# A change to a kernel

A Trainium2 kernel in raw Bass. Each change is traced through the code before it is run; then its result is given, and at the end why.

## The inputs

From the reference program:

~~~python
kernel_name = 'mk_gnn_resnorm_d4_gnn_r8_53d14e'
~~~

The reference program's inputs, by name, type and shape:

~~~text
x: float32 [12500, 64]
src: int32 [200000]
dst: int32 [200000]
edge_attr_32: float32 [200000, 32]
edge_type_32: int32 [200000]
L0_gnn_W1_l: float32 [64, 64]
L0_gnn_b1: float32 [64]
L0_gnn_W1_r: float32 [64, 64]
L0_gnn_W2_l: float32 [64, 64]
L0_gnn_b2: float32 [64]
L0_gnn_W2_r: float32 [64, 64]
L2_gnn_relation_emb: float32 [32, 64]
L2_gnn_W: float32 [128, 64]
L3_gnn_W1: float32 [96, 64]
L3_gnn_b1: float32 [64]
L3_gnn_W2: float32 [64, 64]
L3_gnn_b2: float32 [64]
~~~

## The kernel

This version passes the check below. Parts that the changes do not touch are left out, as marked.

~~~python
from contextlib import ExitStack
import concourse.bass as bass
from concourse import mybir
ALU = mybir.AluOpType
ACT = mybir.ActivationFunctionType
AX = mybir.AxisListType.X
F32 = mybir.dt.float32
I32 = mybir.dt.int32
BF16 = mybir.dt.bfloat16
P = 128
NODES = 12500
EDGES = 200000
D = 64
EA = 32
REL = 32
# ... lines 16 to 18 left out
G = 7
J = 1568
JG = J // G
T = (P * J + 99 * (P - 1)) // P
TG = T // G
# ... lines 24 to 30 left out
assert T == 1666 and T % (2 * G) == 0 and J % (2 * G) == 0
assert J < PACK and J * (PACK + 1) < 1 << 24 and PAIRS % UP == 0
class Chain:
    def __init__(self, eng, sem):
        self.eng, self.sem, self.n, self.loop = eng, sem, 0, 0
    def inc(self, ins):
        ins.then_inc(self.sem, 1)
        self.n += 1
        return self.n
    def wait_for(self, n):
        self.eng.wait_ge(self.sem, self.loop + n)
    def wait(self):
        self.eng.wait_ge(self.sem, self.loop + self.n)
    def link(self, ins):
        self.inc(ins)
# ... lines 46 to 52 left out
def build(nc, A, out):
    with ExitStack() as ctx:
        def sb(name, shape, dt=F32):
            return ctx.enter_context(nc.sbuf_tensor(name, shape, dt))
        def sem(name):
            return ctx.enter_context(nc.semaphore(name))
        def dram(name, shape, dt=F32):
            return nc.dram_tensor(name, shape, dt, kind="Internal").ap()
        NA = NB * D
        nodes12 = sb("nodes12", [P, 2 * NA])
        nodes = [sb("nodes0", [P, NA]), nodes12[:, 0:NA], nodes12[:, NA:2 * NA], sb("nodes3", [P, NB * (D + 1)]),
                 sb("nodes4", [P, NA])]
        far = {o: sb(f"far_{o}", [P, T], I32) for o in "ds"}
        loc = {o: sb(f"loc_{o}", [P, T]) for o in "ds"}
        rel = sb("rel", [P, T])
        tblk_sb = sb("tblk", [33, TG * 8], I32)
        tblk = {"d": tblk_sb[0:1, :], "s": tblk_sb[32:33, :]}
        ident = sb("ident", [P, P])
        ident16 = sb("ident16", [P, P], BF16)
        before = sb("before", [P, P])
        ones = sb("ones", [P, P])
        iota_n = sb("iota_n", [P, P])
        small = sb("small", [P, 8])
        cnt = sb("cnt", [P, NB])
        base = sb("base", [P, NB])
        counts2 = sb("counts2", [P, PAIRS])
        pair_no = sb("pair_no", [P, UP])
        S = [sb(f"S{h}", [P, G * P]) for h in range(2)]
        ST = [sb(f"ST{h}", [P, G * P]) for h in range(2)]
        M = [sb(f"M{h}", [P, G * 96]) for h in range(2)]
        GP = G * P
        ST16 = [ST[k // 2][:].bitcast(BF16)[:, (k % 2) * GP:(k % 2 + 1) * GP] for k in range(4)]
        def slots(array):
            s16 = [array[:, 2 * GP:4 * GP].bitcast(BF16)[:, k * GP:(k + 1) * GP] for k in range(4)]
            return [S[0][:], S[1][:], array[:, 0:GP], array[:, GP:2 * GP]], s16, array[:, 4 * GP:NA]
        M2 = [sb(f"M2{h}", [P, G * 65]) for h in range(2)]
        nidx = [sb(f"nidx{h}", [P, G], I32) for h in range(4)]
        ps = [ctx.enter_context(nc.psum_tensor(f"ps{i}", [P, 512], F32)) for i in range(8)]
        rec_d = dram("rec_d", [P * T, 2 + EA])
        rec_s = dram("rec_s", [P * T, 3])
# ... lines 93 to 110 left out
        def pool_wait(pool, s, v):
            pool.wait_ge(s, v)
            pool.sem_inc(s_nop, 1)
        with nc.Block() as block:
            @block.gpsimd
            def _(pool):
                nc.gpsimd.iota(iota_n[:], pattern=[[1, P]], base=0, channel_multiplier=0,
                               allow_small_or_imprecise_dtypes=True).then_inc(s_const, 1)
                nc.gpsimd.memset(ident[:], 0.0).then_inc(s_const, 1)
# ... lines 120 to 122 left out
                nc.gpsimd.affine_select(out=ident[:], in_=ident[:], compare_op=ALU.not_equal, fill=1.0,
# ... lines 124 to 136 left out
        def rank(o):
            W, PW, rec = width[o], pay_width[o], recs[o]
            near_in, far_in = (A["dst"], A["src"]) if o == "d" else (A["src"], A["dst"])
            nearI, farI, relI = view(0, 0).bitcast(I32), view(0, 1).bitcast(I32), view(0, 2).bitcast(I32)
            pair, mask, scan, pos = view(1, 0), view(1, 1), view(1, 2), view(1, 3)
            weight, first, odd = view(0, 0), view(0, 1), view(0, 2)
            packed, low, high, step_up = (S[1][:, 64 * k:64 * k + PAIRS] for k in range(4))
# ... lines 144 to 146 left out
            iota_t = cmp = nodes[2][:, 2 * J:2 * J + T]
# ... lines 148 to 165 left out
            def pool(pl):
                pl.wait_ge(s_v, v0 + 1)
                nc.gpsimd.iota(iota_t, pattern=[[1, T]], base=0, channel_multiplier=0,
                               allow_small_or_imprecise_dtypes=True).then_inc(s_pe, 1)
            def vector(dve):
# ... lines 171 to 185 left out
                c.inc(nc.vector.tensor_scalar(weight, odd, PACK - 1.0, 1.0, ALU.mult, ALU.add))
# ... lines 187 to 190 left out
                c.link(nc.vector.scalar_tensor_tensor(out=scan, in0=scan, scalar=float(NB), in1=mask,
                                                      op0=ALU.mult, op1=ALU.add))
# ... lines 193 to 195 left out
                c.link(nc.vector.tensor_copy(pair_no[:], iota_n[:, 0:UP]))
                with dve.Fori(0, PAIRS // UP, 1) as i:
                    c.enter(i, 5 * UP + 1)
                    for j in range(UP):
# ... lines 200 to 202 left out
                        c.link(nc.vector.tensor_tensor_scan(scan, ones[:, 0:1].to_broadcast([P, J]), mask, zero,
                                                            ALU.mult, ALU.add))
                        c.inc(nc.vector.tensor_scalar(counts2[:, bass.ds(i * UP + j, 1)], scan[:, J - 1:J], 0.0, None,
                                                      ALU.add))
                        c.link(nc.vector.scalar_tensor_tensor(out=mask, in0=pair, scalar=number, in1=scan,
                                                              op0=ALU.is_equal, op1=ALU.mult))
                        c.link(nc.vector.tensor_tensor(pos, pos, mask, ALU.add))
                    c.link(nc.vector.tensor_scalar(pair_no[:], pair_no[:], float(UP), None, ALU.add))
# ... lines 211 to 221 left out
                c.link(nc.vector.tensor_scalar(totI, ps[0][0:NB, 0:1], float(P - 1), None, ALU.add))
# ... lines 223 to 228 left out
                c.link(nc.vector.tensor_scalar(S[0][0:NB, 0:NB], ident[0:NB, 0:NB], small[0:NB, 4:5], float(P),
# ... lines 230 to 232 left out
                c.inc(nc.vector.tensor_scalar(base[:], ps[2][:, 0:NB], -1.0, None, ALU.add))
                for q in range(7):
                    row = tblk[o].rearrange("p (g w) -> p g w", w=8)[:, 34 * q:34 * q + 34, 0:G]
                    src = ps[3 + q // 2][0:1, (q % 2) * 256:(q % 2) * 256 + 238].rearrange("p (g w) -> p g w", w=G)
                    c.inc(nc.vector.tensor_scalar(row, src, -1.0, None, ALU.add))
# ... lines 238 to 244 left out
                c.inc(nc.vector.tensor_tensor(pos, scan, mask, ALU.add))
# ... lines 246 to 248 left out
                c.link(nc.vector.tensor_copy(pair_no[:], iota_n[:, 0:UP]))
                with dve.Fori(0, PAIRS // UP, 1) as i:
                    c.enter(i, 3 * UP + 1)
                    for j in range(UP):
                        q = bass.ds(i * UP + j, 1)
                        c.link(nc.vector.tensor_scalar(first, odd, step_up[:, q], low[:, q], ALU.mult, ALU.add))
                        c.link(nc.vector.scalar_tensor_tensor(out=mask, in0=pair, scalar=pair_no[:, j:j + 1], in1=first,
                                                              op0=ALU.is_equal, op1=ALU.mult))
                        c.link(nc.vector.tensor_tensor(pos, pos, mask, ALU.add))
                    c.link(nc.vector.tensor_scalar(pair_no[:], pair_no[:], float(UP), None, ALU.add))
# ... lines 259 to 264 left out
                c.link(nc.vector.scalar_tensor_tensor(out=scan, in0=mask, scalar=float(T), in1=scan,
                                                      op0=ALU.mult, op1=ALU.add))
                c.link(nc.vector.tensor_copy(posI, scan))
                vn[0] = c.n
            def tensor(pe):
# ... lines 270 to 276 left out
                nc.tensor.matmul(ps[2][:, 0:NB], ones[0:NB, :], S[0][0:NB, 0:NB], start=True, stop=False)
                nc.tensor.matmul(ps[2][:, 0:NB], before[:], cnt[:], start=False, stop=True)
                for q in range(7):
                    last = nc.tensor.matmul(ps[3 + q // 2][0:1, (q % 2) * 256:(q % 2) * 256 + 238],
                                            ones[0:NB, 0:1], cmp[0:NB, 238 * q:238 * q + 238],
                                            start=True, stop=True)
                last.then_inc(s_pe, 1)
# ... lines 284 to 287 left out
        def scatter(o):
# ... lines 289 to 296 left out
            def sync(sp):
                ea_v = A["ea"].rearrange("(p j) w -> p (j w)", p=P)
                def load(i, h, first):
                    if not first:
                        sp.wait_ge(s_st[h], st0 + i)
                    sp.dma_start(M[h][:, 0:G * EA], ea_v[:, bass.ds((2 * i + h) * (G * EA), G * EA)]
# ... lines 303 to 305 left out
                with sp.Fori(1, TR, 1) as i:
                    for h in range(2):
                        load(i, h, False)
            def scalar(act):
                def stage_group(i, h, first):
                    if not first:
                        act.wait_ge(s_scat[h], sc0 + i * (16 * G))
                    g = 2 * i + h
                    nc.scalar.copy(nidx[h][:], posI[:, bass.ds(g * G, G)]).then_inc(s_ac[h], 1)
                    nc.scalar.copy(stage[h][:, :, 0:PW], pay[:, bass.ds(g * G, G), :]).then_inc(s_ac[h], 1)
                    if o == "d":
                        act.wait_ge(s_ea[h], ea0 + 16 * i + 16)
                        nc.scalar.copy(stage[h][:, :, 2:W], eabuf[h]).then_inc(s_ac[h], 1)
                    act.wait_ge(s_ac[h], ac0 + NC * i + NC)
                    act.sem_inc(s_st[h], 1)
                for h in range(2):
                    stage_group(0, h, True)
                with act.Fori(1, TR, 1) as i:
                    for h in range(2):
                        stage_group(i, h, False)
            def pool(pl):
                with pl.Fori(0, TR, 1) as i:
# ... lines 328 to 339 left out
        def readback_d():
            W, CT = width["d"], 49
            trips = T // CT // 2
            buf = [nodes[1][:, h * CT * W:(h + 1) * CT * W] for h in range(2)]
            rv = rec_d.rearrange("(p t) w -> p (t w)", p=P)
            def sync(sp):
                def load(i, h, first):
                    if not first:
                        sp.wait_ge(s_cp[h], i * 2)
                    sp.dma_start(buf[h], rv[:, bass.ds((2 * i + h) * (CT * W), CT * W)]).then_inc(s_rd[h], 16)
                for h in range(2):
                    load(0, h, True)
                with sp.Fori(1, trips, 1) as i:
                    for h in range(2):
                        load(i, h, False)
            def vector(dve):
                with dve.Fori(0, trips, 1) as i:
                    for h in range(2):
                        dve.wait_ge(s_rd[h], 16 * i + 16)
                        col = bass.ds((2 * i + h) * CT, CT)
                        records = buf[h].rearrange("p (t w) -> p t w", w=W)
                        rows = buf[h].bitcast(I32).rearrange("p (t w) -> p t w", w=W)[:, :, 0]
                        nc.vector.tensor_copy(far["d"][:, col], rows).then_inc(s_cp[h], 1)
                        nc.vector.tensor_copy(loc["d"][:, col], records[:, :, 1]).then_inc(s_cp[h], 1)
            return sync, vector
# ... lines 365 to 373 stand in the diff
        rcnt = cnt
        nv = [sb(f"nv{i}", [P, NB]) for i in range(3)]
        dinv = sb("dinv", [P, NB])
        s_lc, s_lt, s_la, s_lm, s_lo = (sem(n) for n in ("s_lc", "s_lt", "s_la", "s_lm", "s_lo"))
# ... lines 378 to 448 stand in the diff
                @block.vector
                def _(dve):
                    c = Chain(dve, s_v)
                    c.n = vn[0]
                    f(c)
                    vn[0] = c.n
        def bc(v):
            return v[:, :].unsqueeze(2).to_broadcast([P, NB, D])
        s_sq = sem("s_sq")
        sq_n = [0]
        def root(v, r):
            with nc.Block() as block:
# ... lines 461 to 464 left out
                def _(dve):
# ... lines 466 to 471 left out
                    c.link(nc.vector.tensor_tensor(r[:], r[:], nv[2][:], ALU.add))
# ... lines 473 to 475 left out
        def layernorm(a, b, dst):
            def moments(c):
                c.link(nc.vector.tensor_reduce(nv[0][:], a, AX, ALU.add))
# ... lines 479 to 481 left out
                c.link(nc.vector.tensor_reduce(nv[0][:], b, AX, ALU.add))
                c.link(nc.vector.tensor_scalar(nv[0][:], nv[0][:], 1.0 / D, EPS_LN, ALU.mult, ALU.add))
            def scale(c):
                c.link(nc.vector.reciprocal(nv[1][:], nv[1][:]))
                c.link(nc.vector.tensor_tensor(dst, a, bc(nv[1]), ALU.mult))
# ... lines 487 to 489 left out
        def l2norm(a, b, dst):
            def squares(c):
                c.link(nc.vector.tensor_tensor(b, a, a, ALU.mult))
                c.link(nc.vector.tensor_reduce(nv[0][:], b, AX, ALU.add))
            def scale(c):
                c.link(nc.vector.tensor_scalar(nv[1][:], nv[1][:], EPS_L2, None, ALU.max))
                c.link(nc.vector.reciprocal(nv[1][:], nv[1][:]))
                c.link(nc.vector.tensor_tensor(dst, a, bc(nv[1]), ALU.mult))
# ... lines 498 to 500 left out
        def store_table(tab, parts):
            with nc.Block() as block:
                @block.sync
                def _(sp):
                    tv = tab.rearrange("(p b) w -> p b w", p=P)
                    for src, lo, hi in parts:
                        sp.dma_start(tv[:, :, lo:hi], src).then_inc(s_dma, 16)
                    sp.wait_ge(s_dma, dma_n[0] + 16 * len(parts))
            dma_n[0] += 16 * len(parts)
        s_ix = [sem(f"s_ix{h}") for h in range(2)]
        ga = [[sem(f"s_ga{n}_{h}") for h in range(2)] for n in range(5)]
        s_oh, s_grp, s_acc, s_add = sem("s_oh"), sem("s_grp"), sem("s_acc"), sem("s_add")
        n_ix, n_pass, n_g, n_acc = [0], [0], [0], [0]
        R = TG // 2
        iota_b = iota_n[:, :].unsqueeze(1).to_broadcast([P, G, P])
        def tile_blocks(engine, o, g):
            return nc.values_load_multi_w_load_instructions(
                tblk[o][:, bass.ds(g * 8, G)], engines=[engine], min_val=0, max_val=NB - 1,
                skip_runtime_bounds_check_because="a tile's block is a count of buckets minus one")[1]
        def stage_indices(act, o, i, h, first):
            g = 2 * i + h
            if not first:
                act.wait_ge(s_grp, n_g[0] + 2 * i + h - 1)
            nc.scalar.copy(nidx[h][:], far[o][:, bass.ds(g * G, G)]).then_inc(s_ix[h], 1)
        def gather_rows(pool, s_ga, tab, i, h, stride, w):
            pool_wait(pool, s_ix[h], n_ix[0] + i + 1)
            for k in range(G):
                pool.indirect_dma_start(M[h][:, k * stride:k * stride + w], None, tab[:, :],
                                        bass.IndirectOffsetOnAxis(nidx[h][:, k:k + 1], 0)).then_inc(s_ga[h], 16)
        def onehot(dve, o, i, h, first):
            g = 2 * i + h
            if not first:
                dve.wait_ge(s_grp, n_g[0] + 2 * i + h - 1)
            near = loc[o][:, bass.ds(g * G, G)].unsqueeze(2).to_broadcast([P, G, P])
            nc.vector.tensor_tensor(S[h][:].rearrange("p (g n) -> p g n", g=G), iota_b, near,
                                    ALU.is_equal).then_inc(s_oh, 1)
        def add_tiles(dve, o, i, h, bank):
# ... lines 538 to 540 left out
            for k in range(G):
                a = acc[:, bass.ds(blk[k], 1), :]
                nc.vector.tensor_tensor(a, a, bank[:, k * 65:(k + 1) * 65].unsqueeze(1), ALU.add).then_inc(s_add, 1)
                dve.wait_ge(s_add, (n_acc[0] + g) * G + k + 1)
            dve.sem_inc(s_acc, 1)
        def seg_pass(o, tab, first_steps=None):
            s_ga = ga[n_pass[0]]
            with nc.Block() as block:
                @block.scalar
                def _(act):
                    for h in range(2):
                        stage_indices(act, o, 0, h, True)
                    with act.Fori(1, R, 1) as i:
# ... lines 554 to 556 left out
                def _(pool):
                    with pool.Fori(0, R, 1) as i:
                        for h in range(2):
                            gather_rows(pool, s_ga, tab, i, h, 65, D)
                    for h in range(2):
                        pool.wait_ge(s_ga[h], 16 * G * R)
                @block.vector
                def _(dve):
# ... lines 565 to 573 left out
                    with dve.Fori(1, R, 1) as i:
# ... lines 575 to 578 left out
                    add_tiles(dve, o, R - 1, 1, ps[1])
                @block.tensor
                def _(pe):
                    def group(i, h, first):
                        g = 2 * i + h
                        pe.wait_ge(s_oh, n_g[0] + g + 1)
                        if not first:
                            pe.wait_ge(s_acc, n_acc[0] + g - 1)
                        pe.wait_ge(s_ga[h], 16 * G * (i + 1))
                        for k in range(G):
                            last = nc.tensor.matmul(ps[h][:, k * 65:(k + 1) * 65], S[h][:, k * P:(k + 1) * P],
                                                    M[h][:, k * 65:(k + 1) * 65], start=True, stop=True)
                        last.then_inc(s_grp, 1)
                    for h in range(2):
                        group(0, h, True)
                    with pe.Fori(1, R, 1) as i:
                        for h in range(2):
                            group(i, h, False)
            n_ix[0] += R
# ... lines 598 to 641 left out
            block.gpsimd(scat_pool)
            block.vector(read_vector)
        dma_n[0] += loads + 16
        sorted_s = nodes[2][:, 0:T * 3]
        with nc.Block() as block:
            @block.sync
            def _(sp):
                sp.dma_start(sorted_s, rec_s.rearrange("(p t) w -> p (t w)", p=P)).then_inc(s_dma, 16)
            @block.vector
            def _(dve):
                c = Chain(dve, s_v)
                c.n = vn[0]
                clear_acc(c)
                ones_column(c)
                dve.wait_ge(s_dma, dma_n[0] + 16)
                records = sorted_s.rearrange("p (t w) -> p t w", w=3)
                c.inc(nc.vector.tensor_copy(far["s"][:, :],
                                            sorted_s.bitcast(I32).rearrange("p (t w) -> p t w", w=3)[:, :, 0]))
                c.inc(nc.vector.tensor_copy(loc["s"][:, :], records[:, :, 1]))
                c.inc(nc.vector.tensor_copy(rel[:, :], records[:, :, 2]))
                c.wait()
                vn[0] = c.n
        dma_n[0] += 16
        seg_pass("d", table[0])
# ... lines 666 to 677 left out
        vector_steps(lambda c: c.link(nc.vector.tensor_tensor(Y, Y, X, ALU.add)))
# ... lines 679 to 683 left out
        for layer in range(3):
            store_table(table[layer % 2], [(Z, 0, D)])
            def l1_sum(c):
                if layer == 0:
                    c.inc(nc.vector.tensor_copy(Y, X))
                else:
                    c.inc(nc.vector.tensor_tensor(Y, Y, H, ALU.add))
                clear_acc(c)
            seg_pass("s", table[layer % 2], l1_sum)
            def l1_step(c):
                c.link(nc.vector.tensor_tensor(acc[:, :, 0:D], acc[:, :, 0:D], bc(dinv), ALU.mult))
                c.link(nc.vector.tensor_tensor(H, acc[:, :, 0:D], H, ALU.add))
            vector_steps(l1_step)
            l2norm(H, Z, H)
            if layer < 2:
                vector_steps(lambda c: c.link(nc.vector.tensor_tensor(Z, H, bc(dinv), ALU.mult)))
        def l1_end(c):
            c.link(nc.vector.tensor_tensor(Y, Y, H, ALU.add))
            c.link(nc.vector.scalar_tensor_tensor(out=Y, in0=Y, scalar=0.25, in1=X, op0=ALU.mult, op1=ALU.add))
        vector_steps(l1_end)
        layernorm(Y, H, X)
# ... lines 705 to 711 stand in the diff
        run = [sb(f"run{h}", [P, G + 1]) for h in range(2)]
        fac = [sb(f"fac{h}", [P, G]) for h in range(4)]
        fresh = far["d"][:].bitcast(F32)
        s_at = {n: sem("s_at_" + n) for n in ("st", "stc", "p", "mask", "v", "vt", "max", "me", "arg", "ex", "w", "agg",
                                              "fac", "own", "acc", "s32", "out")}
        n_at = [0, 0]
        SL = 4
        ga4 = [[sem(f"s_gb{n}_{h}") for h in range(SL)] for n in range(2)]
        s_ix4 = [sem(f"s_iy{h}") for h in range(SL)]
        def need(eng, s, v):
            if not isinstance(v, int) or v > 0:
                eng.wait_ge(s, v)
        def schedule(eng, step, extra, enter=None, leave=None):
            PEEL = SL + 2
            for t in range(PEEL):
                step(t, t % SL, t // SL)
            LOOPS = (TG - PEEL) // SL - 1
            with eng.Fori(0, LOOPS, 1) as i:
                if enter:
                    enter(i)
                for u in range(SL):
                    step(i * SL + (PEEL + u), (PEEL + u) % SL, i + (PEEL + u) // SL)
            if leave:
                leave(LOOPS)
            for t in range(PEEL + SL * LOOPS, TG + extra):
                step(t, t % SL, t // SL)
        def there(t, lo=0, hi=TG):
            return not isinstance(t, int) or lo <= t < hi
        def attention_pass(hop, tab, P3):
# ... lines 741 to 748 left out
            with nc.Block() as block:
                @block.gpsimd
                def _(pool):
                    def step(t, u, turn):
                        pool_wait(pool, s_ix4[u], ix0[u] + turn + 1)
                        for k in range(G):
                            pool.indirect_dma_start(M4[u][:, k * 96:(k + 1) * 96], None, tab[:, :],
                                                    bass.IndirectOffsetOnAxis(nidx[u][:, k:k + 1], 0)
                                                    ).then_inc(s_ga[u], 16)
                    schedule(pool, step, 0)
# ... lines 759 to 761 left out
                def _(act):
                    def stage(g, u):
                        need(act, q["w"], b0 + g - SL + 1 if not isinstance(g, int) or g >= SL else 0)
                        nc.scalar.copy(nidx[u][:], far["s"][:, bass.ds(g * G, G)]).then_inc(s_ix4[u], 1)
                    def step(t, u, turn):
                        w = (u + 1) % SL
                        v = (u + 2) % SL
                        x = (u + 3) % SL
                        if there(t + 1):
                            act.wait_ge(q["st"], b0 + t + 2)
                            nc.scalar.copy(ST16[w], turned).then_inc(q["stc"], 1)
                            act.wait_ge(s_oh, n_g[0] + t + 2)
                            if there(t - 1):
                                act.wait_ge(q["vt"], b0 + t)
                            nc.scalar.activation(V[w % 2], S16[w], ACT.Copy, bias=-BIG,
                                                 scale=BIG).then_inc(q["mask"], 1)
                        if there(t - 2):
                            act.wait_ge(q["max"], b0 + t - 1)
                            nc.scalar.activation(fac[v][:], fac[v][:], ACT.Exp).then_inc(q["fac"], 1)
                            act.wait_ge(q["arg"], b0 + t - 1)
                            if there(t - 4):
                                act.wait_ge(s_grp, n_g[0] + t - 3)
                            Wv = M2[v % 2][:, 0:G * 65].rearrange("p (g w) -> p g w", w=65)
                            nc.scalar.activation(Wv[:, :, D], sc[v][:], ACT.Exp).then_inc(q["ex"], 1)
                            act.wait_ge(q["ex"], b0 + t - 1)
                        if there(t - 5):
                            g = t - 5
                            blk = tile_blocks(mybir.EngineType.Activation, "s", g)
                            act.wait_ge(q["acc"], b0 + g + 1)
                        for k in range(G):
                            if there(t - 2):
                                ins = nc.scalar.activation(Wv[:, k, 0:D], M4[v][:, k * 96:k * 96 + D], ACT.Copy,
                                                           scale=Wv[:, k, D:D + 1])
                                if k == G - 1:
                                    ins.then_inc(q["w"], 1)
                            if there(t - 5):
                                need(act, q["out"], (b0 + g) * G + k)
                                nc.scalar.copy(acc[:, bass.ds(blk[k], 1), :],
                                               sums[x % 2][:, k + 1:k + 2, :]).then_inc(q["out"], 1)
                        if there(t + 1):
                            if there(t - 3):
                                act.wait_ge(s_grp, n_g[0] + t - 2)
                            nc.scalar.copy(S4[w], S16[w]).then_inc(q["s32"], 1)
                        if there(t - 2) and there(t + 2):
                            stage(t + 2, v)
                    def stage_first(act):
                        act.wait_ge(q["st"], b0 + 1)
                        nc.scalar.copy(ST16[0], turned).then_inc(q["stc"], 1)
                        act.wait_ge(s_oh, n_g[0] + 1)
                        nc.scalar.activation(V[0], S16[0], ACT.Copy, bias=-BIG, scale=BIG).then_inc(q["mask"], 1)
                        nc.scalar.copy(S4[0], S16[0]).then_inc(q["s32"], 1)
# ... lines 813 to 815 left out
                    schedule(act, step, 5)
                @block.tensor
                def _(pe):
                    def turn_onehots(g, u):
                        pe.wait_ge(s_oh, n_g[0] + g + 1)
                        need(pe, q["stc"], b0 + g)
                        for k in range(G):
                            last = nc.tensor.transpose(turned[:, k * P:(k + 1) * P],
                                                       S16[u][:, k * P:(k + 1) * P], ident16[:])
                        last.then_inc(q["st"], 1)
                    def near_part(g, u):
# ... lines 827 to 830 left out
                        for k in range(G):
                            for j in range(3):
                                last = nc.tensor.matmul(ps[4 + u % 2][:, k * REL:(k + 1) * REL],
                                                        ST16[u][:, k * P:(k + 1) * P],
                                                        P3[:, bass.ds(blk[k], 1), j * REL:(j + 1) * REL],
                                                        start=(j == 0), stop=(j == 2))
                        last.then_inc(q["p"], 1)
                    def step(t, u, turn):
                        v, w = (u + 3) % SL, (u + 1) % SL
                        if there(t + 1):
                            turn_onehots(t + 1, w)
                        if there(t - 3):
                            x = (u + 1) % SL
                            pe.wait_ge(q["w"], b0 + t - 2)
                            pe.wait_ge(q["s32"], b0 + t - 2)
                            if there(t - 5):
                                pe.wait_ge(q["acc"], b0 + t - 4)
                            for k in range(G):
                                last = nc.tensor.matmul(ps[6 + x % 2][:, k * 65:(k + 1) * 65],
                                                        S4[x][:, k * P:(k + 1) * P],
                                                        M2[x % 2][:, k * 65:(k + 1) * 65], start=True, stop=True)
                            last.then_inc(s_grp, 1)
                        if there(t + 1):
                            near_part(t + 1, w)
                        if there(t - 1):
                            pe.wait_ge(q["max"], b0 + t)
                            for k in range(G):
                                for j in range(3):
                                    last = nc.tensor.matmul(ps[4 + v % 2][:, 256 + k:257 + k],
                                                            ST16[v][:, k * P:(k + 1) * P],
                                                            run3[v % 2][:, j, k:k + 1], start=(j == 0), stop=(j == 2))
                            last.then_inc(q["me"], 1)
                        if there(t):
                            pe.wait_ge(q["v"], b0 + t + 1)
                            for k in range(G):
                                last = nc.tensor.transpose(ps[2 + k // 4][:, (k % 4) * P:(k % 4 + 1) * P],
                                                           V[u % 2][:, k * P:(k + 1) * P], ident[:])
                            last.then_inc(q["vt"], 1)
                    turn_onehots(0, 0)
                    near_part(0, 0)
                    schedule(pe, step, 3)
                @block.vector
                def _(dve):
                    c = Chain(dve, q["own"])
                    c.n = own0
                    def onehot4(g, u):
# ... lines 877 to 879 left out
                        near = loc["s"][:, bass.ds(g * G, G)].unsqueeze(2).to_broadcast([P, G, P])
                        nc.vector.tensor_tensor(S16[u].rearrange("p (g n) -> p g n", g=G), iota_b, near,
# ... lines 882 to 888 left out
                    def step(t, u, turn):
# ... lines 890 to 894 left out
                        def tile_sum(k):
                            if there(a):
                                c.wait_for(sum_at[0])
                                sum_at[0] = c.inc(nc.vector.scalar_tensor_tensor(
                                    out=R1[:, k + 1, :], in0=R1[:, k, :], scalar=fac[ua][:, k:k + 1],
                                    in1=ps[6 + ua % 2][:, k * 65:(k + 1) * 65], op0=ALU.mult, op1=ALU.add))
                        R0, R1 = sums[1 - ua % 2], sums[ua % 2]
# ... lines 902 to 905 left out
                        if there(m):
                            new, old = run[um % 2], run[1 - um % 2]
                            fr = fresh[:, bass.ds(m * G, G)]
# ... lines 909 to 917 left out
                            max_at = c.inc(nc.vector.tensor_tensor_scan(top, fr, mt[:], new[:, 0:1], ALU.add, ALU.max))
# ... lines 919 to 922 left out
                        if there(m):
                            c.wait_for(max_at)
                            c.inc(nc.vector.tensor_tensor(fac[um][:], new[:, 0:G], fr, ALU.add))
# ... lines 926 to 940 left out
                        if there(t):
# ... lines 942 to 945 left out
                            c.inc(nc.vector.tensor_tensor(tv, iota_n[:, 0:REL].unsqueeze(1).to_broadcast(one),
                                                          rel[:, bass.ds(t * G, G)].unsqueeze(2).to_broadcast(one),
                                                          ALU.is_equal))
                        tile_sum(4)
                        if there(t):
                            dve.wait_ge(s_ga[u], 16 * G * (turn + 1))
                            dve.wait_ge(q["p"], b0 + t + 1)
                            uv_at = c.inc(nc.vector.tensor_tensor(
                                uv, Mv[:, :, D:D + REL],
                                ps[4 + u % 2][:, 0:G * REL].rearrange("p (g r) -> p g r", r=REL), ALU.add))
# ... lines 956 to 960 left out
                        if there(t):
# ... lines 962 to 965 left out
                            c.inc(nc.vector.tensor_reduce(s1[:], uv, AX, ALU.add))
                        c.wait()
                        if there(a):
                            dve.sem_inc(q["acc"], 1)
                        if there(t):
# ... lines 971 to 974 left out
                            nc.vector.tensor_tensor(Vv, Vv, s1[:].unsqueeze(2).to_broadcast([P, G, P]),
                                                    ALU.add).then_inc(q["v"], 1)
# ... lines 977 to 981 left out
                    schedule(dve, step, 4, lambda i: c.enter(i, steps), lambda n: c.leave(n))
# ... lines 983 to 985 left out
        V2 = sb("V2", [P, G * REL])
# ... lines 987 to 1005 left out
        def l2_start(c):
            c.inc(nc.vector.tensor_copy(ident16[:], ident[:]))
            c.inc(nc.vector.tensor_copy(Y, X))
            c.inc(nc.vector.tensor_copy(H, X))
            row = nodes[4][0:1, 0:T]
            c.link(nc.vector.tensor_copy(row.rearrange("p (g w) -> p g w", w=G),
                                         tblk["s"].rearrange("p (g w) -> p g w", w=8)[:, :, 0:G]))
            c.link(nc.vector.tensor_tensor(nodes[4][0:1, T + 1:2 * T], row[:, 1:T], row[:, 0:T - 1], ALU.not_equal))
            c.link(nc.vector.memset(nodes[4][0:1, T:T + 1], 1.0))
        vector_steps(l2_start)
        with nc.Block() as block:
            CH = 476
            @block.tensor
            def _(pe):
                for n, k in enumerate(range(0, T, CH)):
                    w = min(CH, T - k)
                    nc.tensor.matmul(ps[n][:, 0:w], ones[0:1, :], nodes[4][0:1, T + k:T + k + w], start=True,
                                     stop=True).then_inc(s_pe, 1)
            @block.vector
            def _(dve):
                for n, k in enumerate(range(0, T, CH)):
                    w = min(CH, T - k)
# ... lines 1028 to 1030 left out
        for hop in range(2):
# ... lines 1032 to 1034 left out
            def hop_start(c):
# ... lines 1036 to 1040 left out
                c.inc(nc.vector.memset(sums[1], 0.0))
# ... lines 1042 to 1044 left out
            def hop_sum(c):
# ... lines 1046 to 1048 left out
                c.link(nc.vector.tensor_tensor(Y, Y, Z, ALU.add))
            vector_steps(hop_sum)
            l2norm(Y, Z, Y)
            vector_steps(lambda c: c.link(nc.vector.scalar_tensor_tensor(out=H, in0=H, scalar=0.5, in1=Y, op0=ALU.mult,
                                                                         op1=ALU.add)))
# ... lines 1054 to 1059 left out
        vector_steps(lambda c: c.link(nc.vector.tensor_tensor(Y, X, H, ALU.add)))
# ... lines 1061 to 1063 left out
        hT = [V0[0:D + 1, :], work[0:D + 1, 0:GP]]
        w_ea = sb("w_ea", [KE, D])
        w_ea3 = [sb(f"w_ea3_{j}", [KE, D], BF16) for j in range(3)]
# ... lines 1067 to 1069 left out
        def edge_mlp_pass(U3):
# ... lines 1071 to 1080 left out
            UW = 3 * D // 2
# ... lines 1082 to 1088 left out
            with nc.Block() as block:
                @block.sync
                def _(sp):
                    def step(t, u, turn):
                        if there(t - SL):
                            sp.wait_ge(q["split"], t - SL + 1)
                        sp.dma_start(eb[u], rv[:, bass.ds(t * EW, EW)]).then_inc(s_eb[u], 16)
                    for t in range(4):
                        step(t, t, 0)
                    with sp.Fori(1, TG // SL, 1) as i:
                        for u in range(SL):
                            step(i * SL + u, u, i)
                    for t in range(TG // SL * SL, TG):
                        step(t, t % SL, t // SL)
                @block.vector
                def _(dve):
                    c = Chain(dve, q["own"])
                    def one_hots(g, u):
# ... lines 1107 to 1109 left out
                        near = loc["d"][:, bass.ds(g * G, G)].unsqueeze(2).to_broadcast([P, G, P])
                        nc.vector.tensor_tensor(S16[u].rearrange("p (g n) -> p g n", g=G), iota_b, near,
                                                ALU.is_equal).then_inc(s_oh, 1)
                    def split(g, u, turn):
                        dve.wait_ge(s_eb[u], 16 * (turn + 1))
# ... lines 1115 to 1123 left out
                    def accumulate(g, u):
                        blk = tile_blocks(mybir.EngineType.DVE, "d", g)
                        dve.wait_ge(s_grp, g0 + g + 1)
                        for k in range(G):
                            a = acc[:, bass.ds(blk[k], 1), :]
                            c.link(nc.vector.tensor_tensor(a, a, ps[6 + u % 2][:, k * 65:(k + 1) * 65].unsqueeze(1),
                                                           ALU.add))
                        dve.sem_inc(s_acc, 1)
                    def step(t, u, turn):
                        w = (u + 1) % SL
                        if there(t + 1):
                            one_hots(t + 1, w)
                            split(t + 1, w, turn + (u + 1) // SL)
                        if there(t - 3):
                            accumulate(t - 3, w)
# ... lines 1139 to 1143 left out
                def _(act):
                    def copies(g, u):
                        blk = tile_blocks(mybir.EngineType.Activation, "d", g)
                        if there(g - 2):
                            act.wait_ge(q["h"], g - 1)
                            act.sem_inc(q["run"], 1)
                        for k in range(G):
                            ins = nc.scalar.copy(uc[u % 2][:, k * UW:(k + 1) * UW].unsqueeze(1),
                                                 U3w[:, bass.ds(blk[k], 1), :])
                        ins.then_inc(q["uc"], 1)
                        act.wait_ge(q["st"], g + 1)
                        nc.scalar.copy(ST16[u], turned).then_inc(q["et"], 1)
                        nc.scalar.copy(eT[u % 2], e_turned).then_inc(q["et"], 1)
                        if there(g - SL):
                            act.wait_ge(s_grp, g0 + g - SL + 1)
                        nc.scalar.copy(S4[u], S16[u]).then_inc(q["s32"], 1)
                    def step(t, u, turn):
                        w, v = (u + 1) % SL, (u + 3) % SL
                        if there(t + 1):
                            copies(t + 1, w)
                        if there(t):
                            act.wait_ge(q["h"], t + 1)
                            if there(t - 2):
                                act.wait_ge(q["m"], t - 1)
                            nc.scalar.activation(hT[u % 2][0:D, 0:512], ps[2][0:D, 0:512],
                                                 ACT.Relu).then_inc(q["hc"], 1)
                            nc.scalar.activation(hT[u % 2][0:D, 512:GP], ps[3][0:D, 0:GP - 512],
                                                 ACT.Relu).then_inc(q["hc"], 1)
                        if there(t - 1):
                            act.wait_ge(q["m"], t)
                            if there(t - 3):
                                act.wait_ge(s_grp, g0 + t - 2)
                            nc.scalar.activation(M2[v % 2][:, 0:G * 65].rearrange("p (g w) -> p g w", w=65)[:, :, 0:D],
                                                 ps[4][:, 0:G * D].rearrange("p (g w) -> p g w", w=D),
                                                 ACT.Relu).then_inc(q["mc"], 1)
# ... lines 1179 to 1181 left out
                def _(pe):
                    def turn_over(g, u):
# ... lines 1184 to 1189 left out
                        for k in range(G):
                            last = nc.tensor.transpose(e_turned[:, k * P:(k + 1) * P], e16[u % 2][:, k, :], ident16[:])
                        last.then_inc(q["st"], 1)
                    def step(t, u, turn):
                        w, v, x = (u + 1) % SL, (u + 3) % SL, (u + 2) % SL
                        if there(t + 1):
                            turn_over(t + 1, w)
                        if there(t):
                            pe.wait_ge(q["et"], 2 * (t + 1))
                            pe.wait_ge(q["uc"], t + 1)
                            if there(t - 1):
                                pe.wait_ge(q["hc"], 2 * t)
                            for k in range(G):
                                o_ap = ps[2 + k // 4][0:D, (k % 4) * P:(k % 4 + 1) * P]
                                for j in range(3):
                                    nc.tensor.matmul(o_ap, uc16[u % 2][:, k, j * D:(j + 1) * D],
                                                     ST16[u][:, k * P:(k + 1) * P], start=(j == 0), stop=False)
                                for j in range(3):
                                    last = nc.tensor.matmul(o_ap, w_ea3[j][:], eT[u % 2][:, k * P:(k + 1) * P],
                                                            start=False, stop=(j == 2))
                            last.then_inc(q["h"], 1)
                        if there(t - 1):
                            pe.wait_ge(q["hc"], 2 * t)
                            if there(t - 2):
                                pe.wait_ge(q["mc"], t - 1)
                            for k in range(G):
                                last = nc.tensor.matmul(ps[4][:, k * D:(k + 1) * D], hT[v % 2][:, k * P:(k + 1) * P],
                                                        wts["w3c"][:], start=True, stop=True)
                            last.then_inc(q["m"], 1)
                        if there(t - 2):
                            pe.wait_ge(q["mc"], t - 1)
                            pe.wait_ge(q["s32"], t - 1)
                            if there(t - 4):
                                pe.wait_ge(s_acc, n_acc[0] + t - 3)
                            for k in range(G):
                                last = nc.tensor.matmul(ps[6 + x % 2][:, k * 65:(k + 1) * 65],
                                                        S4[x][:, k * P:(k + 1) * P],
                                                        M2[x % 2][:, k * 65:(k + 1) * 65], start=True, stop=True)
                            last.then_inc(s_grp, 1)
# ... lines 1229 to 1299 left out
~~~

## The check

Each version is built for the chip and then run in the instruction-level simulator with its race detector on. The run must end, and the outputs must be finite and agree with the reference within bounds. A version can fail by a data race, a semaphore race, a deadlock, NaN or inf, wrong values, a read of memory that it has not written, or a refusal by the build. The simulator fills memory that was never written with NaN and refuses most reads of bytes that still belong to an earlier tile.

## Change 1, to the kernel above

~~~diff
--- before.py
+++ after.py
@@ -365,9 +365,8 @@
         acc = nodes[3][:, 0:NB * (D + 1)].rearrange("p (b w) -> p b w", w=D + 1)
         X, H, Y, Z = (nodes[i][:, 0:NA].rearrange("p (b w) -> p b w", w=D) for i in (0, 1, 2, 4))
         work = sb("work", [P, 2 * 8 * (D + 1)])
-        ct_words, ctT_words = work[:, 0:8 * (D + 1)], work[:, 8 * (D + 1):]
-        ct = ct_words[:, 0:4 * P].rearrange("p (b w) -> p b w", w=P)
-        ctT = ctT_words[:, 0:4 * P]
+        ct = [S[h][:, 0:4 * P].rearrange("p (b w) -> p b w", w=P) for h in range(2)]
+        ctT = [ST[h][:, 0:4 * P] for h in range(2)]
         wts = {n: sb(f"w_{n}", list(A[n].shape)) for n in ("w0a", "w0b", "w3a", "w3c", "WT", "relT")}
         bias = {n: sb(f"b_{n}", [P, D]) for n in ("b0a", "b0b", "b3a")}
         pq_w = sb("pq_w", [D, 2 * REL])
@@ -378,71 +377,82 @@
         lin_n = [0]
         def node_linear(inA, scale, inB, w, bias_ap, relu, dst):
             K = P if inB is not None else D
-            base_n = lin_n[0]
+            n0 = lin_n[0]
             R = NB // 4
+            def exists(i):
+                return not isinstance(i, int) or 0 <= i < R
+            def pieces(eng, step):
+                for i in range(2):
+                    step(i, i)
+                with eng.Fori(1, R // 2 - 1, 1) as r:
+                    for h in range(2):
+                        step(2 * r + h, h)
+                for i in range(R - 3, R):
+                    step(i, i % 2)
             with nc.Block() as block:
                 @block.vector
                 def _(dve):
-                    def gather_cat(i, first):
-                        if not first:
-                            dve.wait_ge(s_lt, base_n + i)
+                    def inputs(i, h):
+                        if exists(i - 2):
+                            dve.wait_ge(s_lt, n0 + i - 1)
                         b4 = bass.ds(i * 4, 4)
                         if scale is None:
-                            a = nc.vector.tensor_copy(ct[:, :, 0:D], inA[:, b4, 0:D])
+                            a = nc.vector.tensor_copy(ct[h][:, :, 0:D], inA[:, b4, 0:D])
                         else:
-                            a = nc.vector.tensor_tensor(ct[:, :, 0:D], inA[:, b4, 0:D],
+                            a = nc.vector.tensor_tensor(ct[h][:, :, 0:D], inA[:, b4, 0:D],
                                                         scale[:, b4].unsqueeze(2).to_broadcast([P, 4, D]), ALU.mult)
                         a.then_inc(s_lc, 1)
                         if inB is not None:
-                            nc.vector.tensor_copy(ct[:, :, D:P], inB[:, b4, 0:D]).then_inc(s_lc, 1)
+                            nc.vector.tensor_copy(ct[h][:, :, D:P], inB[:, b4, 0:D]).then_inc(s_lc, 1)
                         else:
                             dve.sem_inc(s_lc, 1)
-                    gather_cat(0, True)
-                    def finish(i):
-                        dve.wait_ge(s_lm, base_n + i + 1)
+                    def step(i, h):
+                        if exists(i + 2):
+                            inputs(i + 2, h)
+                        dve.wait_ge(s_lm, n0 + i + 1)
                         b4 = bass.ds(i * 4, 4)
-                        src = ps[2][:, 0:4 * D].rearrange("p (b w) -> p b w", w=D)
+                        src = ps[2 + h][:, 0:4 * D].rearrange("p (b w) -> p b w", w=D)
                         if bias_ap is not None:
-                            ins = nc.vector.tensor_tensor(dst[:, b4, :], src, bias_ap.unsqueeze(1).to_broadcast([P, 4, D]), ALU.add)
+                            ins = nc.vector.tensor_tensor(dst[:, b4, :], src,
+                                                          bias_ap.unsqueeze(1).to_broadcast([P, 4, D]), ALU.add)
                         else:
                             ins = nc.vector.tensor_copy(dst[:, b4, :], src)
                         ins.then_inc(s_lo, 1)
-                    with dve.Fori(1, R, 1) as i:
-                        gather_cat(i, False)
-                        finish(i - 1)
-                    finish(R - 1)
+                    inputs(0, 0)
+                    inputs(1, 1)
+                    pieces(dve, step)
                     if relu:
-                        dve.wait_ge(s_lo, base_n + R)
+                        dve.wait_ge(s_lo, n0 + R)
                         nc.vector.tensor_scalar(dst[:, :, :], dst[:, :, :], 0.0, None, ALU.max)
                 @block.tensor
                 def _(pe):
-                    def blocks(i, first):
-                        pe.wait_ge(s_lc, 2 * base_n + 2 * i + 2)
-                        if not first:
-                            pe.wait_ge(s_la, base_n + i)
+                    def turn(i, h):
+                        pe.wait_ge(s_lc, 2 * n0 + 2 * i + 2)
+                        if exists(i - 2):
+                            pe.wait_ge(s_la, n0 + i - 1)
                         for k in range(4):
-                            last = nc.tensor.transpose(ps[0][:, k * P:(k + 1) * P], ct[:, k, :], ident[:])
+                            last = nc.tensor.transpose(ps[h][:, k * P:(k + 1) * P], ct[h][:, k, :], ident[:])
                         last.then_inc(s_lt, 1)
-                        pe.wait_ge(s_la, base_n + i + 1)
-                        if not first:
-                            pe.wait_ge(s_lo, base_n + i)
+                    def step(i, h):
+                        if exists(i + 1):
+                            turn(i + 1, 1 - h)
+                        pe.wait_ge(s_la, n0 + i + 1)
+                        if exists(i - 2):
+                            pe.wait_ge(s_lo, n0 + i - 1)
                         for k in range(4):
-                            last = nc.tensor.matmul(ps[2][:, k * D:(k + 1) * D], ctT[0:K, k * P:(k + 1) * P], w,
-                                                    start=True, stop=True)
+                            last = nc.tensor.matmul(ps[2 + h][:, k * D:(k + 1) * D], ctT[h][0:K, k * P:(k + 1) * P],
+                                                    w, start=True, stop=True)
                         last.then_inc(s_lm, 1)
-                    blocks(0, True)
-                    with pe.Fori(1, R, 1) as i:
-                        blocks(i, False)
+                    turn(0, 0)
+                    pieces(pe, step)
                 @block.scalar
                 def _(act):
-                    def copy(i, first):
-                        act.wait_ge(s_lt, base_n + i + 1)
-                        if not first:
-                            act.wait_ge(s_lm, base_n + i)
-                        nc.scalar.copy(ctT[0:K, :], ps[0][0:K, :]).then_inc(s_la, 1)
-                    copy(0, True)
-                    with act.Fori(1, R, 1) as i:
-                        copy(i, False)
+                    def step(i, h):
+                        act.wait_ge(s_lt, n0 + i + 1)
+                        if exists(i - 2):
+                            act.wait_ge(s_lm, n0 + i - 1)
+                        nc.scalar.copy(ctT[h][0:K, :], ps[h][0:K, :]).then_inc(s_la, 1)
+                    pieces(act, step)
             lin_n[0] += R
         def vector_steps(f):
             with nc.Block() as block:
@@ -705,7 +715,7 @@
         V0 = sb("V0", [P, GP])
         run3 = [sb(f"run3_{h}", [P, 3, G], BF16) for h in range(2)]
         rest = sb("rest", [P, G])
-        sums = [w.rearrange("p (g w) -> p g w", w=D + 1) for w in (ct_words, ctT_words)]
+        sums = [work[:, h * 8 * (D + 1):(h + 1) * 8 * (D + 1)].rearrange("p (g w) -> p g w", w=D + 1) for h in range(2)]
         ty = sb("ty", [P, G * REL])
         sc = [sb(f"sc{h}", [P, G]) for h in range(4)]
         mt = sb("mt", [P, G])
~~~

### Trace

1. The diff, hunk by hunk.
 - Scratch hunk: `ct` becomes two views of `S[h][:, 0:512]` and `ctT` two views of `ST[h][:, 0:512]`. `work` keeps its size.
 - `node_linear`, `pieces`: a new driver that peels trips 0 and 1, loops in pairs and peels the last three.
 - `node_linear`, vector: `inputs` runs two pieces ahead. It writes `ct[h]`, increments `s_lc` and waits on `s_lt`. `step` reads `ps[2 + h]` and increments `s_lo`.
 - `node_linear`, tensor: `turn` writes `ps[h]` one piece ahead, and the matmuls write `ps[2 + h]`. It touches `s_lc`, `s_la`, `s_lo`, `s_lt`, `s_lm`.
 - `node_linear`, scalar: copies `ps[h]` to `ctT[h]`, with `s_lt`, `s_lm`, `s_la`.
 - `sums` hunk: the same two 520-word halves of `work` are named directly.

2. Is every piece done exactly once? The line setting `NB` is left out. `T` counts 99 padded buckets, and `NB // 4` groups must cover the blocks, which fits NB = 100 and R = 25. `Fori(1, 11, 1)` gives r = 1..10, so i = 2..21. The tail `range(22, 25)` gives 22, 23, 24. Parity: `2 * r + h` uses h, and 22, 23, 24 use 0, 1, 0. Each of the 25 pieces occurs once.

3. Do the guards stay right for a loop expression, for which `exists` returns true? Inside the loop `i + 2` is at most 23, `i + 1` at most 22 and `i - 2` at least 0, so true is correct every time. In the tail, vector step 22 fetches 24 and 23 fetches none. Tensor step 23 turns 24 and step 24 turns none.

4. Are the new operands legal, and written before they are read? `S[h]` and `ST[h]` are `[P, 896]` F32, so 512 columns fit. VectorE writes `ct[h]`, TensorE reads it, ScalarE writes `ctT[h][0:K]` and the matmul reads exactly `[0:K]`. With `inB` None, columns D:P of `ct` may be old data or, before any use, unwritten. The transpose reads `ct[h][:, k, :]` in full, which includes them. `S[0]` and `S[1]` are written whole by `onehot` in `seg_pass`, and the previous `ct` had the same unfilled columns from whatever preceded. The order of the hidden calls is left out. `inA[:, :, D:P]` is not consumed, because the output rows D:P are not copied. No failure follows from the printed lines.

5. Can a PSUM bank be touched by two engines at once? Transpose i writes bank i % 2 after `s_la >= n0 + i - 1`, which is copy i-2. For i = 2 that is s_la >= n0+1, so copy 0 is finished. Matmul i writes bank 2 + i % 2 after `s_lo >= n0 + i - 1`, the read-out of i-2. Copy i reads after `s_lt >= n0 + i + 1`, and the read-out follows `s_lm >= n0 + i + 1`. Middle trip 12: transpose 12 waits for s_la n0+11, copy 10. Trip 24: n0+23, copy 22. The Trainium skill's PSUM page asks for a guard by bank and quadrant; these waits give one.

6. Are the SBUF buffers reused safely? `ctT[h]` is rewritten by copy i after `s_lm >= n0 + i - 1`, matmuls i-2. `ct[h]` is rewritten by `inputs(i)` after `s_lt >= n0 + i - 1`, transpose i-2. In place, with `dst` the same array as `inA`, the read-out writes blocks 4i..4i+3 while inputs i+1 and i+2 read later blocks, so they are disjoint. ReLU waits for `s_lo >= n0 + R`.

7. Can the engines wait in a circle? VectorE puts inputs 0 and 1, and input 2 needs transpose 0. TensorE turns 0, then 1 (needs inputs 1), then matmul 0 needs copy 0. VectorE step 1 asks for input 3 after transpose 1, which precedes matmul 0. The chain always moves forward, so no deadlock.

8. Does `s_lc` prove that piece i's inputs are written? `pe.wait_ge(s_lc, 2 * n0 + 2 * i + 2)` wants two increments per piece. With `inB` given, both come from VectorE instructions on a strict FIFO queue, so the count names the piece. With `inB` None the second is `dve.sem_inc(s_lc, 1)`, with nothing waiting for `a` before it. The Trainium skill's PSUM page states that a sequencer-only instruction waits only for earlier instructions to be dispatched, and an increment on one is no completion signal.

9. The None case by hand, n0 = 0. VectorE issues copy A0 (+1 on completion), `sem_inc` (+1 at once), copy A1 (+1 on completion) and `sem_inc` (+1 at once). No wait separates `inputs(0, 0)` from `inputs(1, 1)`. The wait of `turn(0, 0)` is `s_lc >= 2`. Both sequencer increments can meet it with A0 still running; A0 plus the first can meet it as well. Before the change, `gather_cat(1)` waited for `s_lt >= n0 + 1`, so at most two increments existed when the wait for 2 was pending, and both were needed. That closing wait is removed for piece 1.

10. Does it persist? For `turn(1)` the wait is 4. The `sem_inc` of piece 2 needs only transpose 0, so A0 and three sequencer increments give 4 with A1 unfinished. A middle trip i = 12 wants 26, and the run-ahead of one piece again supplies a surplus increment. The transpose would then read `ct[h]` while the copy writes it, a data race behind the ambiguous wait.

11. Is the None branch used? The calls are left out. `K = P if inB is not None else D` and `pq_w` of shape `[D, 2 * REL]`, a weight with only D rows, point to such calls. Elsewhere the kernel places a wait before a `sem_inc` that reports work: `act.wait_ge(s_ac[h], ...)` before `act.sem_inc(s_st[h], 1)`, and the `s_add` wait before `dve.sem_inc(s_acc, 1)`. The new `inputs` has none.

12. `sums`: halves 0..519 and 520..1039 match the former words. `node_linear` no longer writes them, so this only removes an overlap.

13. Weighing: index coverage, banks, buffer reuse and progress all close. The `s_lc` wait with `inB` None can be met by different sets of increments at the first piece on any schedule, with the data race on `ct` as its consequence. The forecast is a semaphore race, subject to a hidden call taking that branch.

Verdict before the run: it fails with a semaphore race (chance of passing: 25 in 100).

### Result

The version failed with a semaphore race.

~~~text
SemaphoreRace: PE (I-5488) waits for semaphore $118 s_lc >= 102, which can be met by DVE (I-5397) (incremented it to 101), DVE (I-5398) (incremented it to 102) and also by DVE (I-5398) (incremented it to 102), DVE (I-5400) (incremented it to 104): on hardware the wait may pass after either.
~~~

## Trying a fix

Steps 8 and 9 found it: the wait for 102 is `turn(0, 0)` with n0 = 50, and I-5398 and I-5400 are likely the bare increments of pieces 0 and 1. Each must first wait for its own copy. No other printed `sem_inc` shows this slip.

~~~diff
--- before.py
+++ after.py
@@ -406,4 +406,5 @@
                             nc.vector.tensor_copy(ct[h][:, :, D:P], inB[:, b4, 0:D]).then_inc(s_lc, 1)
                         else:
+                            dve.wait_ge(s_lc, 2 * n0 + 2 * i + 1)
                             dve.sem_inc(s_lc, 1)
                     def step(i, h):
~~~

With `inB` None the copy brings `s_lc` to 2 * n0 + 2 * i + 1 and only then does the bare increment follow, so every later increment is ordered after both that TensorE counts. The total stays two per piece, and the new wait depends only on an instruction already issued, so no circle arises. The remaining risk is a fault in left-out callers, such as unwritten columns D:P of `ct[h]`. Chance of passing: 88 in 100.

The patched version passed the check.

The pass confirms that the wait before `sem_inc` closes the race, and the check found no second fault; the patched version was not run on a chip. The patch changes only the branch for `inB` None, so its pass also shows that the race lay in that branch. It cures the fault. With `inB` None, VectorE now waits for each copy before issuing anything later, but the two-piece run-ahead stays. "Each must first wait" is too strong: dropping the bare increment and counting only `a.then_inc(s_lc, 1)`, with the counts in TensorE's waits changed to match, would also do. n0 = 50 rests on the left-out `NB`. "No other printed `sem_inc`" is a guess for `dve.sem_inc(s_acc, 1)` in `accumulate`, since the rest of `link` is left out.

## Why change 1 failed

An increment that a wait did not count is safe when it is ordered after the wait, or after the increments that the wait counted. Piece 1's `sem_inc` was ordered after neither.

In the passing kernel, `gather_cat(1)` waited for `s_lt >= base_n + 1`, so only two increments could exist at that point.

On a chip the transpose could read `ct[h]` before the copy has landed, so harm is possible (not run).

The trace in hindsight. The forecast was right. Steps 8 and 9 decided it, from the sequencer increment and the removed `s_lt` wait. Step 10's surplus of one recounts correctly: 14 sequencer increments and 12 copies make 26 at piece 12. The two runs show that a hidden call takes the None branch, which step 11 left open, and the count of 102 fits step 2's inferred R = 25. Step 4 rested on left-out lines for the unfilled columns; the failing run did not settle them, and the patched version passed with those columns still handled the same way. Step 4 also names the wrong array where it says that `inA[:, :, D:P]` is not consumed: the unfilled columns D:P are those of `ct[h]`, which the transpose does read, and ScalarE does not copy the output rows that they become.

To carry over. When a producer is made to run further ahead, list every increment that can exist while each wait is pending. With equal increments, as here, each one that the wait does not count must be ordered after the wait or after the increments that it counts. A sequencer `sem_inc` is not ordered after the completion of a copy issued before it unless a wait or an explicit drain stands between them, so check whether a later piece's increment can replace the missing completion.
